# A change to a kernel

A Trainium2 kernel in raw Bass. Each change is traced through the code before it is run; then its result is given, and at the end why.

## The inputs

The reference program's inputs, by name, type and shape:

~~~text
x: float32 [8, 256, 256]
ctx_1024: float32 [8, 120, 256]
mask_1x1xSxS2_ik0: int32 [1, 1, 256, 120]
L0_xattn_w_q: float32 [256, 256]
L0_xattn_w_k: float32 [256, 256]
L0_xattn_w_v: float32 [256, 256]
L0_xattn_w_o: float32 [256, 256]
L0_ffn_gate_w: float32 [256, 64]
L0_ffn_shared_gate_w: float32 [256, 1]
L0_ffn_shared_gate_up_w: float32 [256, 1024]
L0_ffn_shared_down_w: float32 [512, 256]
L0_ffn_expert_gate_up_w: float32 [64, 256, 256]
L0_ffn_expert_down_w: float32 [64, 128, 256]
L1_xattn_W_q: float32 [256, 256]
L1_xattn_b_q: float32 [256]
L1_xattn_W_k: float32 [256, 256]
L1_xattn_b_k: float32 [256]
L1_xattn_W_v: float32 [256, 256]
L1_xattn_b_v: float32 [256]
L1_xattn_W_o: float32 [256, 256]
L1_xattn_b_o: float32 [256]
L1_ffn_gate_weight: float32 [32, 256]
L1_ffn_gate_bias: float32 [32]
L1_ffn_w_gate: float32 [32, 256, 128]
L1_ffn_w_up: float32 [32, 256, 128]
L1_ffn_w_down: float32 [32, 128, 256]
L1_ffn_shared_w_gate: float32 [256, 128]
L1_ffn_shared_w_up: float32 [256, 128]
L1_ffn_shared_w_down: float32 [128, 256]
L1_ffn_anchor_w_gate: float32 [16, 256, 64]
L1_ffn_anchor_w_up: float32 [16, 256, 64]
L1_ffn_anchor_w_down: float32 [16, 64, 256]
~~~

## The kernel

This version passes the check below. Parts that the changes do not touch are left out, as marked.

~~~python
import numpy as np
import concourse.bass as bass
from concourse import mybir
from contextlib import ExitStack
F32 = mybir.dt.float32
I32 = mybir.dt.int32
U32 = mybir.dt.uint32
ALU = mybir.AluOpType
ACT = mybir.ActivationFunctionType
AX = mybir.AxisListType
P = 128
D = 256
NT = 16
# ... lines 14 to 42 left out
NU = 2 * NT
LEAD = 9
NR = 33856
def constants():
    p = np.arange(P, dtype=np.float32)[:, None]
    j = np.arange(P, dtype=np.float32)[None, :]
    t = np.arange(NT, dtype=np.float32)[None, :, None] * P + p[:, :, None]
    k = np.arange(8, dtype=np.float32)[None, None, :]
    parts = [
        ("ident", (p == j)),
        ("upper", (p < j)),
        ("ones", np.ones((P, P))),
# ... lines 55 to 66 left out
    for name, a in parts:
        place[name] = (at, a.shape[1])
        at += a.shape[1]
        cols.append(np.asarray(a, np.float32))
    return np.ascontiguousarray(np.concatenate(cols, 1)), place
def tile_order():
    order, anchors = list(range(AHEAD)), list(range(T1, NTL))
    for i in range(AHEAD, T1):
        order.append(i)
        if (i + 1 - AHEAD) % EVERY == 0:
            order.append(anchors.pop(0))
# ... lines 78 to 90 left out
        self.engine, self.sems, self.had = engine, sems, {}
    def wait_ge(self, name, n):
        if n > self.had.get(name, 0):
            self.engine.wait_ge(self.sems[name], n)
            self.had[name] = n
class Chain:
    def __init__(self, sem):
        self.sem, self.n = sem, 0
    def up(self):
        self.n += 1
        return self.sem, 1
WNAMES = ["wq0", "wk0", "wv0", "wo0", "wq1", "wk1", "wv1", "wo1"]
SIGNALS = (
    ["l_c", "l_ct", "l_mask", "l_wr0", "l_s0", "l_small", "out"]
# ... lines 105 to 110 left out
    + ["s_kt", "s_tr", "s_q", "s_v", "s_s", "s_t", "s_o", "s_wo", "s_h2t", "s_rt", "s_ps"]
# ... lines 112 to 114 left out
    + ["dv", "d_ln", "d_h", "d_v", "d_cap", "d_mx", "d_pt", "d_cx", "d_x", "d_ln2", "d_hr", "d_lg", "d_sn", "d_sel", "d_ps"]
# ... lines 116 to 118 left out
def build(nc, a, out):
# ... lines 120 to 128 left out
    with ExitStack() as ctx:
        def sb(name, shape, dt=F32):
            return ctx.enter_context(nc.sbuf_tensor(name, shape, dt))
        PS = ctx.enter_context(nc.psum_tensor("PS", [P, 8, 512], F32))
# ... lines 133 to 136 left out
        ident, upper, ones = cst("ident"), cst("upper"), cst("ones")
        X = sb("X", [P, NT, D])
        H2T = sb("H2T", [P, 2, NT * P])
# ... lines 140 to 154 left out
        BO = sb("BO", [1, D])
# ... lines 156 to 158 left out
        SIG = sb("SIG", [P, NT])
# ... lines 160 to 208 left out
        QT = reg(2 * 512).rearrange("p (s c t) -> p s c t", s=2, c=2)
        VAR = reg(NB * 512)
        VA = VAR.rearrange("p (b g e n) -> p b g e n", b=NB, g=8, e=2)
        VAQ = VAR.rearrange("p (b g q d) -> p b g q d", b=NB, g=8, q=4)
        SM = reg(3 * 960).rearrange("p (s h k) -> p s h k", s=3, h=8)
        PT = reg(4 * 512).rearrange("p (s h t) -> p s h t", s=4, h=4)
        CXT = reg(2 * 256).rearrange("p (s c t) -> p s c t", s=2, c=2)
        RCT = reg(2 * 256).rearrange("p (s n) -> p s n", s=2)
        HR = reg(6 * ROW).rearrange("p (s n) -> p s n", s=6)
        BV = reg(D)
        RP = reg(256).rearrange("p (s e) -> p s e", s=4)
        SEL = reg(256).rearrange("p (s e) -> p s e", s=4)
        EQ = reg(12 * R1).rearrange("p (s n) -> p s n", s=2)
        T1_ = reg(256).rearrange("p (s e) -> p s e", s=4)
        SG0R = reg(2048)
        SG0 = SG0R.rearrange("p (c n) -> p c n", c=2)
        AW1 = SG0R.rearrange("p (w c n) -> p w c n", w=4, c=2)
        SD0 = reg(1024).rearrange("p (c n) -> p c n", c=4)
        assert at[0] <= NR
        past = lo + 4096
        late = past + 768 * (HELD - 13)
        ring_at = [for_l0 + 2048 + 768 * i if i < 17 else past + 768 * (i - 13) + 3072 * (i >= HELD) for i in range(NEW)]
        EWR = [R[:, o:o + 768] for o in ring_at]
        BXS = [BX[:, i, :] for i in range(4)] + [R[:, NR - ROW * i:NR - ROW * i + ROW] for i in (3, 2, 1)]
        YTS = [YT[:, i, :] for i in range(3)] + [AS_[:, 3, 0:D], AS_[:, 3, D:2 * D], AS_[:, 2, D:2 * D]]
        YTS0 = YTS[0:3] + [R[:, NR - 3 * ROW - D * i:NR - 3 * ROW - D * (i - 1)] for i in (3, 2, 1)]
        SG0L = R[:, late:late + 2048].rearrange("p (c n) -> p c n", c=2)
        SD0L = R[:, late + 2048:late + 3072].rearrange("p (c n) -> p c n", c=4)
        W1 = R[:, 0:24576].rearrange("p (e n) -> p e n", e=R1)
        WA = R[:, 24576:28672].rearrange("p (l n) -> p l n", l=NA)
        WD = R[0:64, 28672:32768].rearrange("p (l n) -> p l n", l=NA)
        YF = R[:, 0:NT * 1536].rearrange("p (s n) -> p s n", s=NT)
        YA = R[:, 24576:24576 + NT * D].rearrange("p (s n) -> p s n", s=NT)
        CM3 = SG0R[:, 0:E1 * 16].rearrange("p (e j) -> p e j", j=16)
        PADF = SG0R[:, E1 * 16:E1 * 17]
        sg1 = WS1[:, 0:256].rearrange("p (c n) -> p c n", c=2)
        su1 = WS1[:, 256:512].rearrange("p (c n) -> p c n", c=2)
        sd1 = WS1[:, 512:768]
        yv0 = yb0.rearrange("(t k) d -> t (k d)", k=K0)
        yv1 = yb1.rearrange("(t k) d -> t (k d)", k=6)
        yv1p = yv1.rearrange("(n p) m -> p n m", p=P)
        yva = yba.rearrange("(n p) d -> p n d", p=P)
        buf1t = buf1.rearrange("(u p) r -> u p r", p=P)
        S = {name: ctx.enter_context(nc.semaphore(name)) for name in SIGNALS}
        def chunks(name):
            return a[name].rearrange("(c p) n -> p c n", p=P)
        def aw(l, i):
            return (AW1 if l else AW0)[:, i, :, :]
        def ps_scores(u, half):
            return PS[:, (2 * u + half) % 3, :].rearrange("p (h k) -> p h k", k=P)[:, :, 0:SK]
        spot = {}
        def misc(*key):
            return PS[:, spot[key], 0:256]
        def two(ap):
            return ap.rearrange("p (c t) -> p c t", c=2)
        def mm(e, out_, pairs):
            for i, (left, right) in enumerate(pairs):
                m = e.matmul(out_, left, right, start=(i == 0), stop=(i == len(pairs) - 1))
            return m
        def tr2(e, out_, src):
            e.transpose(out_[:, 0:128], src[:, 0:128], ident)
            return e.transpose(out_[:, 128:256], src[:, 128:256], ident)
        def pause(n):
            for _ in range(n):
                yield
        def step(active):
            for g in list(active):
                if next(g, "end") == "end":
                    active.remove(g)
        def result(i):
            j = i - E0
            s = i % NYT if j < 0 else j % NYT
            return s, i // NYT + 1 if j < 0 else (E0 - s + NYT - 1) // NYT + j // NYT + 1
        def all_back(w, i):
            for k in range(i - NYT + 1, i + 1):
                s, n = result(k)
                w.wait_ge(f"yt{s}", 16 * n)
        def width(i):
            return P if ORDER[i] < T1 else 64
        def scattered(w, l, n):
            if l or n >= 0:
                s = n % 6
                w.wait_ge(f"sc{s}", (n // 6 + 1) * 128 if l == 0 else (3 if s < 4 else 2) * 128 + (n // 6 + 1) * 112)
        def waits_x(w, l, n):
            if l == 0:
                w.wait_ge(f"l_x{n // 4}", 16)
            elif n in (0, 2):
                w.wait_ge("d_xc", n // 2 + 1)
            else:
                w.wait_ge("p_xc", 1 if n == 1 else n - 1)
        def sweep(l, main, prepare, finish, first, behind):
            active = [first] if first is not None else []
            lead = LEAD if l else LEAD - 2
            for u in range(-lead if l else 4 - lead, NU + 1):
                if (u + lead) % 4 == 0 and (u + lead) // 4 < NB:
                    active.append(prepare((u + lead) // 4))
                for slot in range(6):
                    main(u, slot)
                    if slot == 4 and u % 2 and 0 <= u - 2:
                        active.append(finish((u - 2) // 2, active))
                    elif u == NU and slot == 5:
                        active.append(finish(NT - 1, active))
                    step(active)
                    if u >= NU - 5 and (slot % 2 or u == NU):
                        step(active)
            active.extend(behind)
            while active:
                step(active)
        block = ctx.enter_context(nc.Block())
        @block.tensor
        def _(e):
            w = Once(e, S)
            def attention(l, behind, ready):
                wq, wk, wv, wo = (aw(l, i) for i in range(4))
                turns = [5, 7]
                reader = {}
                def bank(*key, sem, n):
                    b = turns.pop(0)
                    turns.append(b)
                    if b in reader:
                        w.wait_ge(*reader[b])
                    reader[b] = (sem, n)
                    spot[(l,) + key] = b
                    return PS[:, b, 0:256]
                w.wait_ge(f"l_{WNAMES[4 * l + 1]}", 16)
                w.wait_ge("l_ct", 16)
                if l:
                    w.wait_ge("d_xt", E0)
                    w.wait_ge("d_ac", E0)
                    w.wait_ge("a_yt", E0)
                    w.wait_ge("d_add", 16)
                    w.wait_ge("d_ps", 16)
                    w.wait_ge("d_lg", 16)
                def keys_out(c):
                    for half in range(2):
                        mm(e, PS[:, 2 * c + half, 0:480],
                           [(wk[:, k, c * P:c * P + P], CT[:, k, half * 480:half * 480 + 480]) for k in range(2)]).then_inc(
                               S["s_kt"], 1)
                def values_out(b):
                    w.wait_ge(f"l_{WNAMES[4 * l + 2]}", 16)
                    m = bank("v", b, sem="d_v", n=8 * l + b + 1)
                    mm(e, m[0:SK, :], [(CT[:, k, b * SK:b * SK + SK], wv[:, k, :]) for k in range(2)]).then_inc(S["s_v"], 1)
                def rows_in(b, i):
                    w.wait_ge("l_c", 16)
                    w.wait_ge("d_h", 16 * l + 2 * b + i + 1)
                    tr2(e, bank("ht", 2 * b + i, sem="a_ht", n=16 * l + 2 * b + i + 1), HH[:, b % 2, i, :]).then_inc(S["s_tr"], 1)
                def queries(b, c):
                    w.wait_ge(f"l_{WNAMES[4 * l]}", 16)
                    w.wait_ge("a_ht", 16 * l + 2 * b + 2)
                    m = bank("q", b, c, sem="a_q", n=16 * l + 2 * b + c + 1)
                    mm(e, m, [(wq[:, k, c * P:c * P + P], HT[:, b % 2, k, :]) for k in range(2)]).then_inc(S["s_q"], 1)
                def prepare(b):
                    yield from pause(13)
                    for i in range(2):
                        rows_in(b, i)
                        yield from pause(4)
                    yield from pause(4)
                    for c in range(2):
                        queries(b, c)
                        yield from pause(4)
                    if l == 0 and b + 1 < NB:
                        values_out(b + 1)
                def scores(u):
                    n, b, s = u // 2, u // 4, (u // 4) % 2
                    w.wait_ge("a_q", 16 * l + 2 * b + 2)
                    w.wait_ge("a_kt", 4 * l + 4)
                    w.wait_ge("d_kt", 4 * l + 4)
                    if u > 1:
                        w.wait_ge("a_ex" if l else "d_cap", 64 * l + 2 * u - 1)
                    elif u:
                        w.wait_ge("a_ex" if l else "d_cap", 64 * l + 1)
                    for c in range(2):
                        for half in range(2):
                            r = slice(32 * (2 * (u % 2) + half), 32 * (2 * (u % 2) + half) + 32)
                            x = e.matmul(ps_scores(u, half)[:, 2 * c:2 * c + 2, :], QT[r, s, c, (n % 2) * P:(n % 2) * P + P],
                                         KALL[r, c, b, :, :], start=True, stop=True)
                            if c:
                                x.then_inc(S["s_s"], 1)
                def turn(u, half):
                    z = u % 3
                    w.wait_ge("a_ex", 64 * l + 2 * u + half + 1)
                    if u:
                        if l == 0:
                            w.wait_ge("a_pt", 2 * (u - 1) + half + 1)
                        elif half == 0:
                            w.wait_ge("a_pt", 64 + u)
                        else:
                            w.wait_ge("d_pt", u)
                    for i in range(4):
                        x = e.transpose(PS[0:SK, 3 + half, i * P:i * P + P], SM[:, z, 4 * half + i, :], ident)
                    x.then_inc(S["s_t"], 1)
                def values(u):
                    n = u // 2
                    b = n // 2
                    if l == 0:
                        w.wait_ge("a_pt", 2 * u + 2)
                    else:
                        w.wait_ge("a_pt", 64 + u + 1)
                        w.wait_ge("d_pt", u + 1)
                    w.wait_ge("d_v", 8 * l + b + 1)
                    if n:
                        w.wait_ge("d_cx", 16 * l + n)
                    for what in range(2):
                        for side in range(2):
                            for half in range(2):
                                r = 2 * (u % 2) + half
                                for c in range(2):
                                    q = (r + 2 * c) % 4
                                    left = VA[0:SK, b, 4 * c + r, side, :] if what == 0 else \
                                        cst("pair")[0:SK, 32 * side:32 * side + 32]
                                    x = e.matmul(PS[32 * q:32 * q + 32, 6, 256 * what + P * c:256 * what + P * c + P], left,
                                                 PT[0:SK, 2 * (u % 2) + half, 2 * c + side, :],
                                                 start=(side == 0), stop=(side == 1))
                    x.then_inc(S["s_o"], 1)
                def finish(n, active):
                    s, k = n % 4, n % 2
                    yield from pause(3)
                    pairs = [(CXT[:, k, c, :], wo[:, c, :]) for c in range(2)]
                    w.wait_ge("d_cx", 16 * l + n + 1)
                    w.wait_ge(f"l_{WNAMES[4 * l + 3]}", 48)
                    if l:
                        w.wait_ge("l_small", 128)
                        pairs.append((ones[0:1, :], BO[0:1, :]))
                    mm(e, bank("wo", n, sem="d_x", n=16 * l + n + 1), pairs).then_inc(S["s_wo"], 1)
                    yield from pause(11)
                    w.wait_ge("d_hr", 16 * l + n + 1)
                    tr2(e, bank("h2t", n, sem="a_h2t", n=16 * l + n + 1), HR[:, n % 6, 0:D]).then_inc(S["s_h2t"], 1)
                    ready.add(n)
                    yield from pause(3)
                    w.wait_ge("a_h2t", 16 * l + n + 1)
                    if l == 0:
                        w.wait_ge("l_wr0", 16)
                        m = bank("rt", n, sem="d_lg", n=n + 1)
                        mm(e, m[:, 0:65], [(H2T[:, i, n * P:n * P + P], WR0[:, i, :]) for i in range(2)]).then_inc(S["s_rt"], 1)
                        yield from pause(6)
                    else:
                        w.wait_ge("l_small", 128)
                        m = bank("rt", n, sem="a_sco", n=n + 1)
                        mm(e, m[:, 0:R1], [(H2T[:, i, n * P:n * P + P], WR1[:, i, :]) for i in range(2)]).then_inc(S["s_rt"], 1)
                        yield from pause(14)
                    wd = E1 if l else 64
                    w.wait_ge("d_sel", 16 * l + n + 1)
                    if l:
                        w.wait_ge("d_sum", 17 + n)
                    elif n:
                        w.wait_ge("d_sum", n)
                    else:
                        w.wait_ge("p_set", 1)
                    m = bank("ps", n, sem="d_ps", n=16 * l + n + 1)
                    mm(e, m[:, 0:wd], [(upper, SEL[:, s, 0:wd]), (ones, SUM[:, k, 0:wd])]).then_inc(S["s_ps"], 1)
                    done.add(n)
                def main(u, slot):
                    v, ahead = u - 1, 0 <= u + 1 < NU
                    if u == NU:
                        if slot == 0:
                            values(u - 2)
                        elif slot == 1:
                            turn(v, 0)
                            turn(v, 1)
                        elif slot == 3:
                            values(v)
                    elif slot == 1 and 0 <= u - 2 < NU:
                        values(u - 2)
                    elif slot == 2 and 0 <= v < NU:
                        turn(v, 0)
                    elif slot == 3:
                        if 0 <= v < NU:
                            turn(v, 1)
                        if ahead and (l or u >= 0):
                            scores(u + 1)
                done = set()
                if l == 0:
                    keys_out(0)
                    for i in range(2):
                        rows_in(0, i)
                    keys_out(1)
                    for c in range(2):
                        queries(0, c)
                    scores(0)
                    values_out(0)
                    values_out(1)
                else:
                    for c in range(2):
                        keys_out(c)
                    for b in range(NB):
                        values_out(b)
                def tables():
                    while NT - 1 not in done:
                        yield
                    w.wait_ge("d_sum", 33)
                    m = bank("tot", sem="d_tot", n=1)
                    mm(e, m[:, 0:E1], [(ones, SUM[:, 0, 0:E1])]).then_inc(S["s_tot"], 1)
                    yield from pause(10)
                    w.wait_ge("d_cnt", 4)
                    bank("tab", sem="d_tab", n=1)
                    m = PS[:, spot[1, "tab"], :]
                    for o, col in ((0, 3), (NTL, 2)):
                        e.matmul(m[:, o:o + T1], CNT[:, col:col + 1].broadcast_to([P, P]), ident, start=True, stop=True)
                        x = e.matmul(m[:, o + T1:o + NTL], CNT[:, col + 4:col + 5].broadcast_to([P, P]), ident[:, 0:TA],
                                     start=True, stop=True)
                    x.then_inc(S["s_tab"], 1)
                sweep(l, main, prepare, finish, None, behind + ([tables()] if l else []))
            def shared(l, nchunk, gate, up, down, ready, groups):
                k = nchunk * groups[0]
                for g in groups:
                    while any(4 * g + j not in ready for j in range(4)):
                        yield
                    rhs = [H2T[:, c, g * 512:g * 512 + 512] for c in range(2)]
                    w.wait_ge("a_h2t", 16 * l + 4 * g + 4)
                    if l == 0:
                        w.wait_ge("l_s0", 32 if g < EARLY else 64)
                        w.wait_ge("d_cap", 64)
                        w.wait_ge("a_pt", 64)
                    else:
                        w.wait_ge("l_small", 128)
                        w.wait_ge("a_ex", 128)
                        w.wait_ge("a_pt", 96)
                        w.wait_ge("d_pt", 32)
                    w.wait_ge("d_cx", 16 * l + 16)
                    z0 = k
                    for i in range(nchunk):
                        ws = k % 2
                        if k > 1:
                            w.wait_ge("d_as", 16 * l + k - 1)
                        mm(e, PS[:, 2 * ws, :], [(gate(c, i), rhs[c]) for c in range(2)])
                        mm(e, PS[:, 2 * ws + 1, :], [(up(c, i), rhs[c]) for c in range(2)]).then_inc(S["s_gu"], 1)
                        k += 1
                        yield from pause(6)
                    for j in range(4):
                        n, bk = 4 * g + j, (4, 6)[j % 2]
                        w.wait_ge("d_as", 16 * l + k)
                        if n > 1:
                            w.wait_ge("d_add", 16 * l + n - 1)
                        mm(e, PS[:, bk, 0:256],
                           [(AS_[:, (z0 + i) % 4, j * P:j * P + P], down(i)) for i in range(nchunk)]).then_inc(S["s_dn"], 1)
                        yield from pause(3)
            ready0 = set()
            attention(0, [shared(0, 4, lambda c, i: SG0[:, c, i * P:i * P + P],
                                 lambda c, i: SG0[:, c, 512 + i * P:512 + i * P + P], lambda i: SD0[:, i, :],
                                 ready0, range(EARLY))], ready0)
            def turn_rows(i):
                j = i if i < E0 else i - E0
                w.wait_ge(f"bx{i % NBX}", 16 * (i // NBX + 1))
                if j > 1:
                    w.wait_ge("d_xt", i - 1)
                tr2(e, PS[:, j % 2, 0:256], BXS[i % NBX][:, 0:D]).then_inc(S["s_ta"], 1)
            w.wait_ge("d_as", 4 * EARLY)
# ... lines 556 to 558 left out
            def shared_step(what, k):
                if what == "down":
# ... lines 561 to 564 left out
                    mm(e, PS[:, 6 + j % 2, 0:256],
# ... lines 566 to 571 left out
                if what == "gate":
                    w.wait_ge("a_ss", k)
                    mm(e, PS[:, 6, :], [(SG0L[:, c, i * P:i * P + P], rhs[c]) for c in range(2)])
                else:
                    w.wait_ge("d_as", k)
                    mm(e, PS[:, 7, :], [(SG0L[:, c, 512 + i * P:512 + i * P + P], rhs[c]) for c in range(2)]).then_inc(
                        S["s_gu"], 1)
            w.wait_ge("a_h2t", 16)
            for i in range(-FRONT, E0 + 3):
# ... lines 581 to 585 left out
                if 0 <= i - 1 < E0:
# ... lines 587 to 592 left out
                    for o in range(2):
                        x = mm(e, PS[:, 2 + j % 2, o * P:o * P + P],
# ... lines 595 to 610 left out
            def shared_behind():
                def half(g, weights):
                    w.wait_ge("l_small", 128)
# ... lines 614 to 619 left out
                    return mm(e, PS[:, 2 * (g % 2) + (weights is su1), :],
# ... lines 621 to 693 left out
        def _(e):
# ... lines 695 to 704 left out
            def w_load(i):
                dst, src, sem = (AW1 if i > 3 else AW0)[:, i % 4, :, :], chunks(WNAMES[i]), S["l_" + WNAMES[i]]
                if i % 4 < 3:
                    e.dma_start(dst, src).then_inc(sem, 16)
                else:
                    e.dma_start(dst[:, 0, :], src[:, 0, :]).then_inc(sem, 16)
                    e.dma_start(dst[0:64, 1, :], src[64:P, 1, :]).then_inc(sem, 16)
                    e.dma_start(dst[64:P, 1, :], src[0:64, 1, :]).then_inc(sem, 16)
# ... lines 713 to 728 left out
            for dst, src in (
                    (BV, a["bv"].partition_broadcast(P)), (BO[:, :], a["bo"].unsqueeze(0)), (BQK[:, :], a["bqk"]),
                    (GB[:, :], a["gbias"].partition_broadcast(P)), (WR1[:, :, :], chunks("gate1")),
                    (sg1, chunks("sg1")), (su1, chunks("su1")), (sd1, a["sd1"])):
                e.dma_start(dst, src).then_inc(S["l_small"], 16)
# ... lines 734 to 736 left out
            def e0_load(i):
                s = i % NEW
                if 5 <= i < NEW:
                    w.wait_ge("s_s", 64)
                    w.wait_ge("s_o", 32)
                    w.wait_ge("s_wo", 16)
# ... lines 743 to 759 left out
            for i in range(NT - 6, NT):
# ... lines 761 to 775 left out
            def yl_loads():
# ... lines 777 to 779 left out
                for n in range(NT):
                    if n + 3 < NT:
# ... lines 782 to 785 left out
                waits_x(w, 1, NT - 1)
# ... lines 787 to 796 left out
            w.wait_ge("s_wo", 32)
# ... lines 798 to 807 left out
            def bx1_load(i):
                w.wait_ge("d_tab", 1)
                r = e.value_load(TU[0:1, ORDER[i]:ORDER[i] + 1], min_val=0, max_val=DUM_A)
                if i == 0:
                    for n in range(NT - 6, NT):
# ... lines 813 to 820 left out
                elif i == 16:
                    w.wait_ge("pad_b", 16 * 16)
                elif i == FIRST_A:
                    w.wait_ge("pad_s", 16 * 12)
                    w.wait_ge("pad_a", 16 * 16)
                w.wait_ge("s_ta", E0 + max(0, i - NBX + 1))
                w.wait_ge("d_wc", E0 + max(0, i - NBX + 1))
                g = E0 + i
                e.dma_start(BXS[g % NBX], buf1t[bass.ds(r, 1), :, :].rearrange("a p r -> (a p) r")).then_inc(
                    S[f"bx{g % NBX}"], 16)
            def yf_load(n):
                if n == 0:
                    w.wait_ge("s_y", E0 + ROUTED)
                    all_back(w, E0 + ROUTED - 1)
                e.dma_start(YF[:, 2 * n:2 * n + 2, :], yv1p[:, 2 * n:2 * n + 2, :]).then_inc(S[f"yf{n % 4}"], 16)
            for i in range(NBX):
                bx1_load(i)
            for i in range(NTL + 3):
                if i + NBX < NTL:
                    bx1_load(i + NBX)
                if 10 <= i < 42 and i % 4 == 2:
                    pad(R1 + (i - 10) // 4)
                n = i - ROUTED - 3
                if 0 <= n < NB:
                    if n >= 4:
                        w.wait_ge("d_xf", 2 * (n - 3))
                    yf_load(n)
            w.wait_ge("s_y", E0 + NTL)
            all_back(w, E0 + NTL - 1)
            for g in range(4):
                e.dma_start(YA[:, 4 * g:4 * g + 4, :], yva[:, 4 * g:4 * g + 4, :]).then_inc(S[f"ya{g}"], 16)
        @block.gpsimd
        def _(e):
            w = Once(e, S)
            e.memset(Z[:, :], 0.0).then_inc(S["p_z"], 1)
            e.memset(VAR, 0.0).then_inc(S["p_va"], 1)
            e.memset(SUM[:, :, :], 0.0).then_inc(S["p_set"], 1)
            e.memset(R8[:, :, :, :], NEG).then_inc(S["p_set"], 1)
            e.memset(GS[:, :, :], NEG).then_inc(S["p_set"], 1)
            def scatter(l, n):
                w.wait_ge("d_ri", 16 * l + n + 1)
                w.wait_ge("a_d", 16 * l + n + 1)
                if l == 0:
                    w.wait_ge("z_b0", 16 * 8)
                for k in range(K1 if l else K0):
                    keep_pace(l)
                    e.indirect_dma_start(
                        out=(buf1 if l else buf0)[:, :], out_offset=bass.IndirectOffsetOnAxis(
                            ap=RI[:, n % 6, k:k + 1].bitcast(U32), axis=0),
                        in_=HR[:, n % 6, :], in_offset=None,
                        bounds_check=((DUM_A + 1) if l else E0) * P - 1, oob_is_err=False).then_inc(S[f"sc{n % 6}"], 16)
                    yield from pause(1 + k % 2)
            at_now = [0, 0]
            def main(u, slot):
                at_now[:] = [u, slot]
            def keep_pace(l):
                u, slot = at_now
                if 0 <= u < NU:
                    if l == 0:
                        w.wait_ge(("d_cap", "d_cap", "d_mx", "d_mx", "a_ex", "a_ex")[slot], 2 * u + (1, 2, 1, 2, 2, 2)[slot])
                    else:
                        w.wait_ge(("d_mx", "a_ex", "d_mx", "a_ex", "a_ex", "a_ex")[slot], 64 + 2 * u + (1, 1, 2, 2, 2, 2)[slot])
            def finish_of(l):
                def finish(n, active):
                    yield from pause(38 if l else 30)
                    yield from scatter(l, n)
                return finish
            def nothing(*_):
                yield
            sweep(0, main, nothing, finish_of(0), None, [])
            def put_back(i, yb, bound):
                w.wait_ge("a_yt", i + 1)
                w.wait_ge("d_di", i + 1)
                j = i if i < E0 else i - E0
                e.indirect_dma_start(
                    out=yb[:, :], out_offset=bass.IndirectOffsetOnAxis(ap=DI[:, j:j + 1].bitcast(U32), axis=0),
                    in_=(YTS0 if i < E0 else YTS)[result(i)[0]], in_offset=None, bounds_check=bound, oob_is_err=False).then_inc(
                        S[f"yt{result(i)[0]}"], 16)
            w.wait_ge("z_y0", 16 * 16)
            for i in range(E0):
                put_back(i, yb0, 2048 * K0 - 1)
            def y_add():
                for n in range(NT):
                    if n not in (0, 2):
                        yl = YL[n % 3]
                        w.wait_ge(f"yl{n % 3}", 16 * (n // 3 + 1))
                        e.tensor_tensor(yl[:, 0:1024], yl[:, 0:1024], yl[:, 1024:2048], ALU.add).then_inc(*py.up())
                        for wd in (512, 256):
                            w.wait_ge("p_y", py.n)
                            e.tensor_tensor(yl[:, 0:wd], yl[:, 0:wd], yl[:, wd:2 * wd], ALU.add).then_inc(*py.up())
                        w.wait_ge("p_y", py.n)
                        w.wait_ge("d_add", 16 if n >= 4 * BESIDE else 4 * BESIDE)
                        e.tensor_tensor(X[:, n, :], X[:, n, :], yl[:, 0:256], ALU.add).then_inc(S["p_xc"], 1)
                    yield from pause(7)
            py = Chain(S["p_y"])
            sweep(1, main, nothing, finish_of(1), y_add(), [])
            w.wait_ge("d_pad", 1)
            for x in range(16, 32):
                r = e.value_load(PAD[0:1, x:x + 1], min_val=0, max_val=DUM_A * P)
                e.dma_start(buf1[bass.ds(r, P), :], Z[:, :]).then_inc(S["pad_b"], 16)
            for i in range(NTL):
                yb, bound = (yb1, 2048 * 6 - 1) if ORDER[i] < T1 else (yba, 2047)
                put_back(E0 + i, yb, bound)
        @block.scalar
        def _(e):
            w = Once(e, S)
            own = Chain(S["a_own"])
            e.preload_act_table_set("natural_log_exp_and_others")
            w.wait_ge("p_z", 1)
            for u in (DUM, DUM_A):
                e.dma_start(buf1[u * P:u * P + P, :], Z[:, :]).then_inc(S["z_dum"], 16)
            def attention(l, behind, ready):
                def rstd(s, m, sem):
                    ve, rs = NW[:, s, 0, 0:m], NW[:, s, 1, 0:m]
                    e.activation(ve, ve, ACT.Ln).then_inc(*own.up())
                    w.wait_ge("a_own", own.n)
                    e.activation(rs, ve, ACT.Exp, scale=-0.5).then_inc(S[sem], 1)
                def keys_in(half):
                    w.wait_ge("s_kt", 4 * l + half + 1)
                    src = PS[:, half, 0:480].rearrange("p (b k) -> p b k", b=4)
                    for side in range(2):
                        dst = KALL[:, 0, 4 * half:4 * half + 4, side, :]
                        if l == 0:
                            w.wait_ge("l_c", 16)
                            e.activation(dst, src, ACT.Copy, scale=cst("side")[:, side:side + 1]).then_inc(S["a_kt"], 1)
                        else:
                            w.wait_ge("d_bq", 2)
                            e.activation(dst, src, ACT.Identity, bias=BKM[:, side:side + 1],
                                         scale=cst("side")[:, side:side + 1]).then_inc(S["a_kt"], 1)
# ... lines 950 to 952 left out
                def rows_in(b, i):
# ... lines 954 to 956 left out
                    e.copy(HT[:, b % 2, :, i * P:i * P + P], two(misc(l, "ht", 2 * b + i))).then_inc(S["a_ht"], 1)
                def queries_in(b, c):
# ... lines 959 to 961 left out
                    if l == 0:
                        e.activation(QT[:, b % 2, c, :], misc(l, "q", b, c), ACT.Copy, scale=0.25).then_inc(S["a_q"], 1)
                    else:
                        w.wait_ge("d_bq", 2)
                        e.activation(QT[:, b % 2, c, :], misc(l, "q", b, c), ACT.Identity, bias=BQK[:, c:c + 1],
# ... lines 967 to 989 left out
                def exps(u, half):
# ... lines 991 to 995 left out
                    for i in range(4):
                        h = 4 * half + i
                        x = e.activation(SM[:, z, h, :], src[:, i, :], ACT.Exp, bias=MX[:, z, h:h + 1])
# ... lines 999 to 1013 left out
                def finish(n, active):
# ... lines 1015 to 1022 left out
                    e.copy(H2T[:, :, n * P:n * P + P], two(misc(l, "h2t", n))).then_inc(S["a_h2t"], 1)
# ... lines 1024 to 1027 left out
                    if l == 0:
# ... lines 1029 to 1033 left out
                        e.activation(EW8[:, s, :], M8[:, s, :], ACT.Exp, bias=SC1[:, s, 0:1],
                                     accum_out=SC1[:, s, 1:2]).then_inc(S["a_ew"], 1)
                    else:
                        yield from pause(2)
                        w.wait_ge("s_rt", 16 + n + 1)
                        e.activation(T1_[:, s, 0:R1], misc(l, "rt", n)[:, 0:R1], ACT.Exp, scale=-1.0).then_inc(S["a_sco"], 1)
                def main(u, slot):
                    here, v = 0 <= u < NU, u - 1
                    if u == NU:
# ... lines 1043 to 1046 left out
                        elif slot == 4:
                            rest(NT - 1)
# ... lines 1049 to 1143 left out
            w.wait_ge("s_wo", 32)
# ... lines 1145 to 1170 left out
        def _(e):
# ... lines 1172 to 1174 left out
            def attention(l, route, rows, first, behind, ready, xc):
                def values_in(b):
                    m = misc(l, "v", b)[0:SK, :].rearrange("p (g e d) -> p g e d", g=8, e=2)
# ... lines 1178 to 1203 left out
                def stats(ns, s):
                    for i, n in enumerate(ns):
                        if s < 2:
                            waits_x(w, l, n)
                        else:
                            w.wait_ge("d_x", 16 * l + n + 1)
# ... lines 1210 to 1274 left out
                def divide(n):
# ... lines 1276 to 1278 left out
                    if n > 1:
                        w.wait_ge("s_wo", 16 * l + n - 1)
                    e.tensor_tensor(CXT[:, s, :, :], two(PS[:, 6, 0:256]), two(RCT[:, s, :]), ALU.mult).then_inc(S["d_cx"], 1)
                def finish(n, active):
                    gs = 2 + n % 2
                    yield from pause(5)
                    w.wait_ge("s_wo", 16 * l + n + 1)
                    e.tensor_tensor(X[:, n, :], misc(l, "wo", n), X[:, n, :], ALU.add).then_inc(S["d_x"], 1)
# ... lines 1287 to 1298 left out
                def main(u, slot):
                    here, v = 0 <= u < NU, u - 1
                    if u == NU:
                        if slot == 2 and l:
                            turned(v)
                        elif slot == 5:
                            divide(NT - 1)
# ... lines 1306 to 1340 left out
            def route0(n):
                s = n % 4
                hr = HR[:, n % 6, :]
                m = misc(0, "rt", n)
# ... lines 1345 to 1376 left out
            def rows0(n):
                s, k = n % 4, n % 2
                PO = misc(0, "ps", n)[:, 0:64]
# ... lines 1380 to 1398 left out
            def add0(n, bank):
                e.scalar_tensor_tensor(out=X[:, n, :], in0=PS[:, bank, 0:256], scalar=SIG[:, n:n + 1], in1=X[:, n, :],
# ... lines 1401 to 1405 left out
            w.wait_ge("l_small", 128)
# ... lines 1407 to 1453 left out
            def y_add():
                for n in range(NT):
# ... lines 1456 to 1576 left out
            def totals():
                w.wait_ge("s_tot", 1)
                e.tensor_copy(TOT[:, :], misc(1, "tot")[:, 0:E1]).then_inc(S["d_tot"], 1)
                w.wait_ge("d_tot", 1)
                w.wait_ge("s_wo", 32)
# ... lines 1582 to 1584 left out
            def rows1(n):
                if n == NT - 1:
                    totals()
                s = n % 4
                PO = misc(1, "ps", n)[:, 0:E1]
# ... lines 1590 to 1614 left out
                            S["d_add"], 2)
                yield from pause(28)
                gated(0)
                yield from pause(7)
                gated(1)
                yield
                add(0)
                yield from pause(4)
                gated(2)
                yield from pause(2)
                add(1)
                yield
                gated(3)
                yield
                add(2)
                add(3)
            def tables():
                while NT - 1 not in pos_done:
                    yield
                e.tensor_tensor(CM3, TOT[:, :].unsqueeze(2).broadcast_to([P, E1, 16]),
                                cst("step").unsqueeze(1).broadcast_to([P, E1, 16]), ALU.is_gt).then_inc(*dv.up())
                yield
                w.wait_ge("dv", dv.n)
                e.tensor_reduce(TIL[:, :], CM3, AX.X, ALU.add).then_inc(*dv.up())
                yield
                w.wait_ge("dv", dv.n)
                two_ = ((slice(0, R1), R1 - 1, 0, DUM), (slice(R1, E1), NA - 1, SEG_A, DUM_A))
                for es, top, lowest, dummy in two_:
                    e.tensor_tensor_scan(CUM[:, es], ones[:, 0:es.stop - es.start], TIL[:, es], 0.0, ALU.mult, ALU.add).then_inc(
                        *dv.up())
                yield
                w.wait_ge("dv", dv.n)
                w.wait_ge("d_pad", 1)
                part = cst("part")
                for i, (es, top, lowest, dummy) in enumerate(two_):
                    c = CNT[:, 4 * i:4 * i + 4]
                    e.tensor_scalar(CMP[:, es], CUM[:, es], part, 0.0, ALU.is_le, ALU.add, accum_out=c[:, 0:1]).then_inc(*dv.up())
                    e.scalar_tensor_tensor(out=PADF[:, es], in0=CUM[:, es], scalar=part, in1=TIL[:, es], op0=ALU.is_le,
                                           op1=ALU.mult, accum_out=c[:, 1:2]).then_inc(*dv.up())
                    yield
                w.wait_ge("dv", dv.n)
                for i, (es, top, lowest, dummy) in enumerate(two_):
                    c = CNT[:, 4 * i:4 * i + 4]
                    e.tensor_scalar(c[:, 2:3], c[:, 0:1], float(SEG), c[:, 1:2], ALU.mult, ALU.subtract).then_inc(*dv.up())
                    w.wait_ge("dv", dv.n)
                    e.tensor_scalar(c[:, 2:3], c[:, 2:3], part, float(lowest), ALU.add, ALU.add).then_inc(*dv.up())
                    w.wait_ge("dv", dv.n)
                    e.tensor_scalar(c[:, 2:3], c[:, 2:3], float(dummy), None, ALU.min).then_inc(S["d_cnt"], 1)
                    e.tensor_scalar(c[:, 3:4], c[:, 0:1], float(top), None, ALU.min).then_inc(S["d_cnt"], 1)
                    yield
                w.wait_ge("s_tab", 1)
                m = PS[:, spot[1, "tab"], :]
                e.tensor_copy(TI[:, :], m[:, 0:NTL]).then_inc(*dv.up())
                e.tensor_copy(TE[:, 0:T1], m[:, 0:T1]).then_inc(*dv.up())
                e.tensor_scalar(TE[:, T1:NTL], m[:, T1:NTL], float(R1), None, ALU.add).then_inc(*dv.up())
                e.tensor_copy(TU[:, :], m[:, NTL:2 * NTL]).then_inc(S["d_tab"], 1)
            combine = y_add()
            for _ in shared(0, 4, ready0, add0, range(BESIDE, 4)):
                next(combine, None)
            ready1 = set()
            attention(1, route1, rows1, combine, [shared_behind(), tables()], ready1, xc)
            def yf_add(n):
                yl = YF[:, n, :]
                w.wait_ge(f"yf{n // 2 % 4}", 16 * (n // 8 + 1))
                e.tensor_tensor(yl[:, 0:768], yl[:, 0:768], yl[:, 768:1536], ALU.add).then_inc(*dv.up())
                t = dv.n
                w.wait_ge("dv", t)
                w.wait_ge("d_add", 32)
                e.tensor_tensor(X[:, n, :], X[:, n, :], yl[:, 512:768], ALU.add).then_inc(*dv.up())
                e.tensor_tensor(yl[:, 0:256], yl[:, 0:256], yl[:, 256:512], ALU.add).then_inc(*dv.up())
                w.wait_ge("dv", dv.n)
                e.tensor_tensor(X[:, n, :], X[:, n, :], yl[:, 0:256], ALU.add).then_inc(S["d_xf"], 1)
            w.wait_ge("d_tab", 1)
            for i in range(NTL + 3):
                if i < NTL:
                    xt_copy(E0 + i)
                    w.wait_ge(f"bx{(E0 + i) % NBX}", 16 * ((E0 + i) // NBX + 1))
                    matches(E0 + i, TE[:, ORDER[i]:ORDER[i] + 1])
                if 0 <= i - 1 < NTL:
                    j, wd = i - 1, width(i - 1)
                    w.wait_ge("a_sl", E0 + j + 1)
                    if j > 1:
                        w.wait_ge("s_t2", j - 1)
                    e.tensor_tensor(AC[:, j % 2, 0:wd], SL[:, j % 2, 0:wd], PS[:, 2 + j % 2, wd:2 * wd], ALU.mult).then_inc(
                        S["d_ac"], 1)
                if ROUTED + 6 <= i:
                    yf_add(i - ROUTED - 6)
            for n in range(NTL + 3 - ROUTED - 6, NT):
                yf_add(n)
            for g in range(4):
                ns = slice(4 * g, 4 * g + 4)
                w.wait_ge(f"ya{g}", 16)
                w.wait_ge("d_xf", 4 * g + 4)
                e.tensor_tensor(X[:, ns, :], X[:, ns, :], YA[:, ns, :], ALU.add).then_inc(S["d_out"], 1)
def by_partition(gate, up, down=None):
    n = gate.shape[0]
    both = np.stack([gate.reshape(n, 2, P, -1), up.reshape(n, 2, P, -1)], 3)
    a = both.transpose(2, 0, 1, 3, 4).reshape(P, n, -1)
    return a if down is None else np.concatenate([a, down.transpose(1, 0, 2)], 2)
def kernel(**inputs):
    import concourse.bacc as _bacc
    from concourse.bass_utils import run_bass_kernel_spmd as _run
    g = {k: np.asarray(v) for k, v in inputs.items()}
# ... lines 1718 to 1749 left out
~~~

## The check

Each version is built for the chip and then run in the instruction-level simulator with its race detector on. The run must end, and the outputs must be finite and agree with the reference within bounds. A version can fail by a data race, a semaphore race, a deadlock, NaN or inf, wrong values, a read of memory that it has not written, or a refusal by the build. The simulator fills memory that was never written with NaN and refuses most reads of bytes that still belong to an earlier tile.

## Change 1, to the kernel above

~~~diff
--- before.py
+++ after.py
@@ -258,7 +258,8 @@
             return PS[:, (2 * u + half) % 3, :].rearrange("p (h k) -> p h k", k=P)[:, :, 0:SK]
         spot = {}
         def misc(*key):
-            return PS[:, spot[key], 0:256]
+            b, o = spot[key]
+            return PS[:, b, o:o + 256]
         def two(ap):
             return ap.rearrange("p (c t) -> p c t", c=2)
         def mm(e, out_, pairs):
@@ -320,7 +321,7 @@
             w = Once(e, S)
             def attention(l, behind, ready):
                 wq, wk, wv, wo = (aw(l, i) for i in range(4))
-                turns = [5, 7]
+                turns = [(5, 0), (7, 0), (5, 256), (7, 256)]
                 reader = {}
                 def bank(*key, sem, n):
                     b = turns.pop(0)
@@ -329,7 +330,7 @@
                         w.wait_ge(*reader[b])
                     reader[b] = (sem, n)
                     spot[(l,) + key] = b
-                    return PS[:, b, 0:256]
+                    return PS[:, b[0], b[1]:b[1] + 256]
                 w.wait_ge(f"l_{WNAMES[4 * l + 1]}", 16)
                 w.wait_ge("l_ct", 16)
                 if l:
@@ -423,13 +424,12 @@
                 def finish(n, active):
                     s, k = n % 4, n % 2
                     yield from pause(3)
-                    pairs = [(CXT[:, k, c, :], wo[:, c, :]) for c in range(2)]
                     w.wait_ge("d_cx", 16 * l + n + 1)
                     w.wait_ge(f"l_{WNAMES[4 * l + 3]}", 48)
-                    if l:
-                        w.wait_ge("l_small", 128)
-                        pairs.append((ones[0:1, :], BO[0:1, :]))
-                    mm(e, bank("wo", n, sem="d_x", n=16 * l + n + 1), pairs).then_inc(S["s_wo"], 1)
+                    m = misc(1, "wo", n) if l else bank("wo", n, sem="d_x", n=n + 1)
+                    for c in range(2):
+                        x = e.matmul(m, CXT[:, k, c, :], wo[:, c, :], start=(l == 0 and c == 0), stop=(c == 1))
+                    x.then_inc(S["s_wo"], 1)
                     yield from pause(11)
                     w.wait_ge("d_hr", 16 * l + n + 1)
                     tr2(e, bank("h2t", n, sem="a_h2t", n=16 * l + n + 1), HR[:, n % 6, 0:D]).then_inc(S["s_h2t"], 1)
@@ -457,6 +457,9 @@
                     m = bank("ps", n, sem="d_ps", n=16 * l + n + 1)
                     mm(e, m[:, 0:wd], [(upper, SEL[:, s, 0:wd]), (ones, SUM[:, k, 0:wd])]).then_inc(S["s_ps"], 1)
                     done.add(n)
+                def bias(n):
+                    w.wait_ge("l_small", 128)
+                    e.matmul(bank("wo", n, sem="d_x", n=16 + n + 1), ones[0:1, :], BO[0:1, :], start=True, stop=False)
                 def main(u, slot):
                     v, ahead = u - 1, 0 <= u + 1 < NU
                     if u == NU:
@@ -467,6 +470,8 @@
                             turn(v, 1)
                         elif slot == 3:
                             values(v)
+                            if l:
+                                bias(NT - 1)
                     elif slot == 1 and 0 <= u - 2 < NU:
                         values(u - 2)
                     elif slot == 2 and 0 <= v < NU:
@@ -476,6 +481,8 @@
                             turn(v, 1)
                         if ahead and (l or u >= 0):
                             scores(u + 1)
+                        if l and u % 2 and u > 1:
+                            bias((u - 3) // 2)
                 done = set()
                 if l == 0:
                     keys_out(0)
@@ -501,7 +508,9 @@
                     yield from pause(10)
                     w.wait_ge("d_cnt", 4)
                     bank("tab", sem="d_tab", n=1)
-                    m = PS[:, spot[1, "tab"], :]
+                    for b in reader:
+                        w.wait_ge(*reader[b])
+                    m = PS[:, spot[1, "tab"][0], :]
                     for o, col in ((0, 3), (NTL, 2)):
                         e.matmul(m[:, o:o + T1], CNT[:, col:col + 1].broadcast_to([P, P]), ident, start=True, stop=True)
                         x = e.matmul(m[:, o + T1:o + NTL], CNT[:, col + 4:col + 5].broadcast_to([P, P]), ident[:, 0:TA],
@@ -1663,7 +1672,7 @@
                     e.tensor_scalar(c[:, 3:4], c[:, 0:1], float(top), None, ALU.min).then_inc(S["d_cnt"], 1)
                     yield
                 w.wait_ge("s_tab", 1)
-                m = PS[:, spot[1, "tab"], :]
+                m = PS[:, spot[1, "tab"][0], :]
                 e.tensor_copy(TI[:, :], m[:, 0:NTL]).then_inc(*dv.up())
                 e.tensor_copy(TE[:, 0:T1], m[:, 0:T1]).then_inc(*dv.up())
                 e.tensor_scalar(TE[:, T1:NTL], m[:, T1:NTL], float(R1), None, ALU.add).then_inc(*dv.up())
~~~

### Trace

1. The diff, hunk by hunk.
 - `misc` now takes a pair and returns `PS[:, b, o:o + 256]`.
 - `turns` becomes four half-banks of banks 5 and 7. `reader` is keyed per half, and `bank` returns the half.
 - `finish` in layer 1 takes its output from `misc(1, "wo", n)` and issues two matmuls with no `start`. Layer 0 still calls `bank`.
 - New `bias(n)` writes ones x BO with `start=True, stop=False`, waiting on `l_small` 128.
 - `main` calls `bias(15)` at u=32 slot 3, and `bias((u-3)//2)` at odd u>1, slot 3.
 - `tables` waits for every reader before a wide write. Both `"tab"` views index `[0]`.

2. Keys and operands. `bias(n)` at u=2n+3 slot 3 precedes `active.append(finish((u - 2) // 2, active))` at slot 4 of the same u, and (2n+1)//2 = n. So n=0 pairs at u=3 and n=14 at u=31. `bias(15)` runs at u=32 slot 3, and finish(15) is appended at slot 5. Key (1,"wo",n) exists before `misc` reads it. `ones[0:1, :]` and `BO[0:1, :]` were operands before, and the `l_small` 128 wait moved with them. Nothing is undefined here.

3. The `tab` write. `m` covers the whole bank, and the matmuls write its columns 0 to 2*NTL. Could it overlay an unread half? `for b in reader: w.wait_ge(*reader[b])` covers all four halves. The entry for tab's own half is already `("d_tab", 1)`, because `bank` sets `reader[b] = (sem, n)` before returning. The loop therefore visits `reader[tab's half] = ("d_tab", 1)` and issues `w.wait_ge("d_tab", 1)` on the tensor queue. `d_tab` is raised by VectorE only after `w.wait_ge("s_tab", 1)`, and `s_tab` is raised by the matmuls below that wait. That is a cycle: TensorE waits for `d_tab`, VectorE waits for `s_tab`. `Once` filters only values already waited for, and nothing earlier on TensorE waits on `d_tab`. Its printed producer is the single `e.tensor_copy(TU[:, :], ...).then_inc(S["d_tab"], 1)`.

4. Can the cycle be escaped? `bank("tab", sem="d_tab", n=1)` runs one line above the loop, in the same `attention(1, ...)`, and `reader` is that call's dictionary. The assignment precedes the loop on every path. `tables()` is in `behind` for l=1 and runs once `done` contains 15. VectorE's `tables` prints `w.wait_ge("s_tab", 1)` before the copy to TU. Nothing closes this, so TensorE stops there on every schedule.

5. Bank sharing before that point. Allocation k uses the half of k-4 and the bank of k-2, and `bank` waits only for the reader of k-4. Layer 0 by hand: rows_in(0) 0,1; queries(0) 2,3; values_out 4,5; prepare(1) rows 6,7, queries 8,9, values_out(2) 10; prepare(2), appended at u=1, rows 11 (u=3 slot 1) and 12 (u=3 slot 5); wo(0) 13 (u=4 slot 1); queries(2,0) 14; queries(2,1) 15 (u=5 slot 5); h2t(0) 16 (u=6 slot 0); wo(1) 17 (u=6 slot 1). 15%4=3 gives (7,256); 17%4=1 gives (7,0).

6. Is wo(1)'s write ordered after ScalarE's read of queries(2,1)? wo(1) waits `d_cx` 2, the `wo0` load, and the reader of allocation 13, `d_x` 1. `d_cx` 2 follows values(3), issued at u=5 slot 1, before queries(2,1). h2t(0) waits `d_hr` 1 and the reader of allocation 12, an `a_ht`. None of these is `a_q` 6, which that ScalarE activation raises. `scores(8)`, which needs `a_q` 6, comes at u=7. The bytes are disjoint, but the Trainium skill's PSUM page says a TensorE write and a ScalarE read of one bank and quadrant collide even in disjoint columns, and asks for a guard by bank and quadrant. The old two-entry `turns` gave that guard by waiting for the bank's last reader. Indirect order through left-out ScalarE lines is possible, but no printed line gives it.

7. The split accumulation group. Is the bias kept until wo? finish(n) reaches wo on call 4, h2t on 15, rt on 18, ps on 32. At u=27 stepping doubles on odd slots. `bias(12)` is at u=27 slot 3, allocation k. finish(11) reaches call 15 at slot 4: h2t(11), k+1. At u=28 slot 0 it reaches call 18: rt(11), k+2, and it stands ahead of finish(12) in `active`. Then finish(12) call 4 issues wo(12).

8. k and k+2 are the two halves of one bank. rt(11) uses `mm` with `start=(i == 0)` over 128 partitions. By the Trainium skill's PSUM page this clears the written bits of the whole 2 KiB bank on those quadrants. wo(12) with `start=False` then overwrites the bias half instead of adding. On a chip the output bias is then lost for tile 12, giving finite wrong values if bo is nonzero.

9. Weighing. Three faults stand. The bank collision is met earliest, in layer 0, at allocation 17 against 15, with no printed wait between them. The lost bias comes near the end of layer 1's attention. The `d_tab` self-wait comes later than both in the run and is certain: it stops the run before any comparison, so wrong values cannot be the first failure. The two weighed here are a bank conflict reported during layer 0 and a hang at `tables`. The hang rests wholly on printed lines and holds on every schedule. The collision depends on left-out ScalarE order and on how the detector treats disjoint columns. The certain fault ranks first: the forecast is a deadlock, with the bank conflict as the alternative.

Verdict before the run: it deadlocks (chance of passing: 2 in 100).

### Result

The version failed with a data race.

~~~text
PsumBankConflict: PSUM bank conflict (core 0): PE WRITE(PS) and the earlier Activation READ(PS) both use PSUM bank 7, partitions 0-31, and nothing orders them: the earlier instruction is Activation instruction #88 and engine PE is only synchronized with Activation instructions through #83.
Prior Instruction I-15742 : ACT Activation wait:S[s_q]>=6 out=[dt.float32@R_set+16256:[[33856, 128], [1, 256]]] in=[dt.float32@PS_set+3840:[[4096, 128], [1, 256]], 0, 0.25, 0] func=ActivationFunctionType.Copy  update:S[a_q]++1
Current Instruction I-289 :  PE Matmult wait:S[d_x]>=1 out=[dt.float32@PS_set+3584:[[4096, 128], [1, 256]]] in=[dt.float32@R_set+13440:[[33856, 128], [1, 256]], dt.float32@R_set+26304:[[33856, 128], [1, 128]]] start_tensor_calc=True stop_tensor_calc=False tile_size=(128, 128) tile_position=(0, 0) 
~~~

## Why change 1 failed

Another version passed the same check. Against the failing version (the hunks that bear on the fault; 5 others are left out):

~~~diff
--- before.py
+++ after.py
@@ -258,8 +258,7 @@
             return PS[:, (2 * u + half) % 3, :].rearrange("p (h k) -> p h k", k=P)[:, :, 0:SK]
         spot = {}
         def misc(*key):
-            b, o = spot[key]
-            return PS[:, b, o:o + 256]
+            return PS[:, spot[key], 0:256]
         def two(ap):
             return ap.rearrange("p (c t) -> p c t", c=2)
         def mm(e, out_, pairs):
@@ -321,7 +320,7 @@
             w = Once(e, S)
             def attention(l, behind, ready):
                 wq, wk, wv, wo = (aw(l, i) for i in range(4))
-                turns = [(5, 0), (7, 0), (5, 256), (7, 256)]
+                turns = [5, 7]
                 reader = {}
                 def bank(*key, sem, n):
                     b = turns.pop(0)
@@ -330,7 +329,7 @@
                         w.wait_ge(*reader[b])
                     reader[b] = (sem, n)
                     spot[(l,) + key] = b
-                    return PS[:, b[0], b[1]:b[1] + 256]
+                    return PS[:, b, 0:256]
                 w.wait_ge(f"l_{WNAMES[4 * l + 1]}", 16)
                 w.wait_ge("l_ct", 16)
                 if l:
@@ -424,12 +423,13 @@
                 def finish(n, active):
                     s, k = n % 4, n % 2
                     yield from pause(3)
+                    pairs = [(CXT[:, k, c, :], wo[:, c, :]) for c in range(2)]
                     w.wait_ge("d_cx", 16 * l + n + 1)
                     w.wait_ge(f"l_{WNAMES[4 * l + 3]}", 48)
-                    m = misc(1, "wo", n) if l else bank("wo", n, sem="d_x", n=n + 1)
-                    for c in range(2):
-                        x = e.matmul(m, CXT[:, k, c, :], wo[:, c, :], start=(l == 0 and c == 0), stop=(c == 1))
-                    x.then_inc(S["s_wo"], 1)
+                    if l:
+                        w.wait_ge("l_small", 128)
+                        pairs.append((ones[0:1, :], BO[0:1, :]))
+                    mm(e, bank("wo", n, sem="d_x", n=16 * l + n + 1), pairs).then_inc(S["s_wo"], 1)
                     yield from pause(11)
                     w.wait_ge("d_hr", 16 * l + n + 1)
                     tr2(e, bank("h2t", n, sem="a_h2t", n=16 * l + n + 1), HR[:, n % 6, 0:D]).then_inc(S["s_h2t"], 1)
@@ -457,9 +457,6 @@
                     m = bank("ps", n, sem="d_ps", n=16 * l + n + 1)
                     mm(e, m[:, 0:wd], [(upper, SEL[:, s, 0:wd]), (ones, SUM[:, k, 0:wd])]).then_inc(S["s_ps"], 1)
                     done.add(n)
-                def bias(n):
-                    w.wait_ge("l_small", 128)
-                    e.matmul(bank("wo", n, sem="d_x", n=16 + n + 1), ones[0:1, :], BO[0:1, :], start=True, stop=False)
                 def main(u, slot):
                     v, ahead = u - 1, 0 <= u + 1 < NU
                     if u == NU:
@@ -508,9 +501,7 @@
                     yield from pause(10)
                     w.wait_ge("d_cnt", 4)
                     bank("tab", sem="d_tab", n=1)
-                    for b in reader:
-                        w.wait_ge(*reader[b])
-                    m = PS[:, spot[1, "tab"][0], :]
+                    m = PS[:, spot[1, "tab"], :]
                     for o, col in ((0, 3), (NTL, 2)):
                         e.matmul(m[:, o:o + T1], CNT[:, col:col + 1].broadcast_to([P, P]), ident, start=True, stop=True)
                         x = e.matmul(m[:, o + T1:o + NTL], CNT[:, col + 4:col + 5].broadcast_to([P, P]), ident[:, 0:TA],
~~~

The new `turns = [(5, 0), (7, 0), (5, 256), (7, 256)]` makes `bank` wait only for the reader of the same half, four allocations back. The other half of that bank was handed out two allocations back, and its reader is not awaited.

In layer 0, allocation 15 is queries(2,1) in (7, 256), whose reader raises `a_q` to 6. Allocation 17 is wo(1) in (7, 0), which waits only for allocation 13's reader, `d_x` 1.

The message agrees. PS_set+3840 is 7*512+256, read by I-15742 after `s_q`>=6. PS_set+3584 is 7*512, written by I-289 after `d_x`>=1. PE is synchronized with Activation through #83, and the read is #88.

The deciding rule is in the Trainium skill's PSUM page and in the message: two engines in one bank and quadrant must be ordered, even when their columns are disjoint.

The repair returns to `turns = [5, 7]` and whole-bank keys. Allocation 17 then waits for allocation 15's reader, `a_q` 6, before writing bank 7. That is a cure, and it is the guard that the first passing kernel had.

A chip would be harmed whenever the two accesses overlap: the page gives a `PSUM_COLLISION` error and mostly wrong data for the colliding reader.

The trace in hindsight. Step 9 went wrong. Steps 5 and 6 had the exact pair, yet step 9 put the later hang first because it "holds on every schedule". It discounted the conflict over "how the detector treats disjoint columns", although step 6 had cited the rule that disjoint columns still collide. A missing wait is judged by ordering, not by lucky timing, and layer 0 runs long before `tables`.

Step 6 also left out a wait. `values(4)`, at u=6 slot 1, issues `w.wait_ge("a_pt", 2 * u + 2)`, which is 10, just before wo(1). That belonged in the list; the message shows that PE's waits reach only #83.

Step 3's self-wait on `d_tab` recounts correctly. The order in steps 7 and 8 also holds: `bias(12)` at k, h2t(11) at k+1, rt(11) at k+2 with `start`. Step 9's placing of the lost bias "near the end of layer 1's attention" is not proved, though: after `bias(1)` at u=5 slot 3, the second `rows_in` of `prepare(3)` takes k+1 at slot 5 and h2t(0) takes k+2, in the same bank, at u=6 slot 0, before wo(1) at slot 1. If those transposes clear the written bits, which no printed line settles, the bias is lost already for tile 1. Neither fault was reached by the run. The passing version has neither: it has no loop over `reader`, and BO sits inside one unbroken `mm` group.

To carry over. When PSUM banks are split into halves with separate readers, check that each new write also waits for the other half's last reader on another engine. When such a conflict is found early in the program, rank it ahead of a certain hang that comes later.
